# A change to a kernel

A Trainium2 kernel in raw Bass. Each change is traced through the code before it is run; then its result is given, and at the end why.

## The inputs

From the reference program:

~~~python
kernel_name = 'mk_lm_tower_d1_tok_ids1024_r4_3a3f6a'
~~~

The reference program's inputs, by name, type and shape:

~~~text
x: int32 [4, 512]
L0_tok_W: float32 [50257, 256]
L0_attn_Wq: float32 [256, 256]
L0_attn_bq: float32 [256]
L0_attn_Wk: float32 [256, 256]
L0_attn_bk: float32 [256]
L0_attn_Wv: float32 [256, 256]
L0_attn_bv: float32 [256]
L0_attn_Wo: float32 [256, 256]
L0_attn_bo: float32 [256]
L0_ffn_W_qkv: float32 [256, 768]
L0_ffn_b_qkv: float32 [768]
L0_ffn_W_gate: float32 [256, 8]
L0_ffn_b_gate: float32 [8]
L0_ffn_W_experts: float32 [8, 256, 256]
L0_ffn_b_experts: float32 [8, 256]
~~~

## The kernel

This version passes the check below. Parts that the changes do not touch are left out, as marked.

~~~python
from contextlib import ExitStack
import numpy as np
import concourse.bass as bass
from concourse import mybir
F32 = mybir.dt.float32
BF16 = mybir.dt.bfloat16
I32 = mybir.dt.int32
U32 = mybir.dt.uint32
ALU = mybir.AluOpType
ACT = mybir.ActivationFunctionType
AX = mybir.AxisListType
P = 128
B = 4
T = 512
NT = T // P
D = 256
NC = D // P
H = 16
HD = D // H
G = 4
GH = H // G
E = 8
TOP_K = 2
PARTS = 3
PRODUCTS = (((0, 1), (0, 2)), ((1, 0), (1, 1)), ((0, 0), (2, 0)))
THIRDS = len(PRODUCTS)
NB = 2 * THIRDS
SHIFT_ROW = NB * HD
KROWS = SHIFT_ROW + 2
VW = 32
VSTRIDE = 20
VCOLS = (H - 1) * VSTRIDE + VW
UNITS = G * NT
EPS = 1e-5
NEG = -1.0e38
SCALE = float(HD) ** -0.5
TWO_ONES = float(np.array([0x3F803F80], np.uint32).view(np.float32)[0])
LOCAL, FULL = 0, 1
LEAD = (7, 6)
TILES = (2, 4)
MAXIMA = (3, 4)
BANKS = (2, 4)
PV_LAG = (2, 1)
WARM, WARM_X = 6, 17
START_STACK, START_SHIFT = 15, 23
START_HEADS = {21: (0, 1), 22: (2, 3), 23: (4,), 24: (5,), 25: (6,)}
STAGES = ((LOCAL, 0), (LOCAL, 1), (LOCAL, 2), (FULL, 0), (LOCAL, 3), (FULL, 1), (FULL, 2), (FULL, 3))
LAST = len(STAGES) - 1
STAGE = {kb: s for s, kb in enumerate(STAGES)}
START = -1
PREPS = {
    START: (("local", 1, 11), ("local", 0, 0)),
    0: (("local", 1, -16), ("local", 2, 1)),
    1: (("out", 0, 0), ("full", 0, 9)),
    2: (("full", 0, -23), ("out", 1, 0), ("local", 3, 9)),
    3: (("out", 2, 0), ("full", 1, 9)),
    4: (("full", 1, -23), ("full", 2, 1), ("route", 0, 28), ("dense", 2, 32)),
    5: (("route", 0, -4), ("dense", 2, 0), ("out", 3, 0), ("full", 3, 9), ("experts", 0, 36)),
    6: (("full", 3, -23), ("experts", 0, 4), ("dense", 3, 29)),
    7: (("experts", 0, -28), ("dense", 3, -3), ("combine", 0, 2), ("combine", 1, 10)),
}
START_SLOTS, VS_ONES = 27, 5
HALF_SLOTS = 2 * UNITS
X_STEP = (6, 7)
Q_STEPS = {"first": (9, 10, 11, 12), "later": (9, 11, 13, 15)}
V_STEPS = {"first": (13, 14), "second": (14, 16), LOCAL: (10, 12), FULL: (8, 8, 9, 10)}
GATE_STEP, COMB_STEP, EB_STEP = 10, 22, (25, 27)
SPLIT_STEP = 20
BIAS_PRODUCTS = ((0, 0), (0, 1), (0, 2), (1, 0), (1, 1), (2, 0))
AO_STEP, WO_STEP = (2, 6), (8, 9)
GATE_STEPS, DENSE_GATE_STEPS = 16, 12
READ_LATER = ("q", "ex", "dx", "o", "eb", "route")
SPARSE = 2
PAIR_TILES = SPARSE * NT
EXPERT_TILES = 2 * PAIR_TILES + E
TILE_JOBS = EXPERT_TILES // 2
BLOCKS = 2 * NT * 2
ROUTE_STEPS = 13
SCATTER_STEP = 4
DENSE_JOBS = 2 * E
W_RING, X_RING, Y_RING = 5, 3, 2
LOAD_STEP, W_STEP, DENSE_W_STEP, STORE_STEP, ADD_STEP = -5, -3, -4, 4, 6
EX_BEFORE = {2: 0, 0: DENSE_JOBS, 3: DENSE_JOBS + TILE_JOBS}
W_BEFORE = {2: 0, 0: E, 3: E + EXPERT_TILES}
def at(b, per_batch, k):
    return b * per_batch + k
def summed_before(per_stage):
    return [sum(per_stage[STAGES[i][0]] for i in range(s)) for s in range(len(STAGES) + 1)]
ROWS_BEFORE = summed_before([H * n for n in TILES])
MAXIMA_BEFORE = summed_before([H * n for n in MAXIMA])
SCORES_BEFORE = summed_before([UNITS * n for n in BANKS])
V_BEFORE = summed_before([len(V_STEPS[kind]) for kind in (LOCAL, FULL)])
MASKS_BEFORE = summed_before([UNITS, 0])
def window_columns(w):
    if w < 2:
        return (0, P) if w == 0 else (P, 3 * P)
    return (w % 2) * 2 * P, (w % 2 + 1) * 2 * P
def maxima_up_to(s, k):
    return MAXIMA_BEFORE[s] + (k + 1 if STAGES[s][0] == FULL else k + 1 + k // 2 + 1)
def maxima_up_to_row(r):
    s = next(i for i in range(len(STAGES)) if ROWS_BEFORE[i] <= r < ROWS_BEFORE[i + 1])
    return maxima_up_to(s, r - ROWS_BEFORE[s])
def rows_beside(s, u):
    kind = STAGES[s][0]
    head = u + LEAD[kind]
    if head < H:
        return [(s, TILES[kind] * head + i) for i in range(TILES[kind])]
    if s == LAST:
        return []
    after = STAGES[s + 1][0]
    first, end = (-(-TILES[after] * LEAD[after] * (head - H + j) // LEAD[kind]) for j in (0, 1))
    return [(s + 1, k) for k in range(first, end)]
def gate_step_no(b, k):
    return GATE_STEPS * min(b, SPARSE) + DENSE_GATE_STEPS * max(b - SPARSE, 0) + k
def last_bank(n):
    if n < W_BEFORE[0]:
        return 2 * n + 1
    if n < W_BEFORE[3]:
        return EX_BEFORE[0] + (n - W_BEFORE[0]) // 2
    return EX_BEFORE[3] + 2 * (n - W_BEFORE[3]) + 1
def begun(s, t):
    per = BANKS[STAGES[s][0]]
    return SCORES_BEFORE[s] + per * (t // 2) + per // 2 * (t % 2) + 1
def first_rows(t):
    return [(0, TILES[LOCAL] * head + i) for head in START_HEADS.get(t, ()) for i in range(TILES[LOCAL])]
def units_times_v(s, u):
    units = []
    if u == 0 and s > 0:
        units.append((s - 1, UNITS - 1))
    if PV_LAG[STAGES[s][0]] <= u < UNITS:
        units.append((s, u - PV_LAG[STAGES[s][0]]))
    return units
def shift_turned(s, u):
    if u % 4 == 2 and (u < 12 or s < LAST):
        return G * s + u // 4 + 1
    return None
def shift_half(s, u):
    return 1 if u == 14 and FULL in (STAGES[s][0], STAGES[min(s + 1, LAST)][0]) else STAGES[s][0]
def output_turned(s, u):
    kind = STAGES[s][0]
    if u == 1 and s > 0:
        return G * s - 1
    if u % 4 == 2 - kind and u > 4:
        return G * s + u // 4 - 1
    return None
def q_step(p):
    return Q_STEPS["first" if p == 0 else "later"]
def v_step(p):
    return V_STEPS[("first", "second")[p] if p < 2 else STAGES[p][0]]
def prep_jobs(what, b, step):
    jobs = []
    if what in ("local", "full"):
        p = STAGE[(LOCAL, FULL)[what == "full"], b]
        jobs += [("x", p, c) for c in range(NC) if step == X_STEP[c]]
        jobs += [("q", p, i) for i in range(4) if step == q_step(p)[i]]
        jobs += [("v", p, j) for j, first in enumerate(v_step(p)) if step == first]
        if what == "full" and step == COMB_STEP:
            jobs.append(("comb", b, 0))
        if what == "full":
            jobs += [("eb", b, j) for j in range(2) if step == EB_STEP[j]]
    if what == "out":
        jobs += [("ao", b, c) for c in range(NC) if step == AO_STEP[c]]
        jobs += [("wo", b, j) for j in range(2) if step == WO_STEP[j]]
    if what == "route" and step == 0:
        jobs.append(("route", b, 0))
    if what == "experts":
        jobs += [(name, b, i) for name, first in (("xs", 0), ("ex", 2)) for i in range(TILE_JOBS)
                 if step == first + 2 * i]
    if what == "dense":
        jobs += [("dx", b, i) for i in range(DENSE_JOBS) if step == 2 * i]
    return jobs
def half_slot_jobs(s, t):
    if s > START and t < 0:
        s, t = s - 1, (START_SLOTS if s == 0 else HALF_SLOTS) + t
    jobs = [("shift", 0, 0)] if s == START and t == START_SHIFT else []
    if s > START:
        if t % 2 == shift_half(s, t // 2) and shift_turned(s, t // 2) is not None:
            jobs.append(("shift", shift_turned(s, t // 2), 0))
        if t % 2 == 1 and output_turned(s, t // 2) is not None:
            jobs.append(("o", output_turned(s, t // 2), 0))
    for what, b, first in PREPS[s]:
        jobs += prep_jobs(what, b, t - first)
    return [job for job in jobs if job[0] not in READ_LATER] + [job for job in jobs if job[0] in READ_LATER]
def all_jobs():
    jobs = []
    for s in range(START, len(STAGES)):
        jobs += [job for t in range(START_SLOTS if s == START else HALF_SLOTS) for job in half_slot_jobs(s, t)]
    return jobs + [("o", G * len(STAGES) - 1, 0)]
JOBS = all_jobs()
JOB = {job: n for n, job in enumerate(JOBS)}
def tower(nc, x, tok_w, wq, bq, wk, bk, wv, bv, wo, bo, wqkv, bqkv, wg, bg, wexp, bexp, out):
    with ExitStack() as ctx:
        def sb(name, shape, dt=F32):
            return ctx.enter_context(nc.sbuf_tensor(name, shape, dt))
        def sem(name):
            return ctx.enter_context(nc.semaphore(name))
        ids = sb("ids", [P, B * NT], I32)
        h = sb("h", [P, B * NT, D])
        xn_local = sb("xn_local", [P, NT, D])
        xn_full = [sb(f"xn_full{k}", [P, NT, D]) for k in (0, 1)]
        xT_local = sb("xT_local", [P, NC, T])
        xT_full = [sb(f"xT_full{k}", [P, NC, T]) for k in (0, 1)]
        AOT = xT_local
        w_q = sb("w_q", [P, NC, D])
        w_k = sb("w_k", [P, NC, D])
        w_v = sb("w_v", [P, NC, D])
        w_o = sb("w_o", [P, NC, D])
        w_qkv = sb("w_qkv", [P, NC, 3 * D + E])
        w_exp = [w_q, w_k, w_v] + [sb(f"w_exp{k}", [P, NC, D]) for k in range(W_RING - 3)]
        xs = [sb(f"xs{k}", [P, 2, D]) for k in range(X_RING)]
        exp_bias, bias_rest = (xs[k][0:E, 0, :] for k in (1, 2))
        bias_parts = xs[0][0:E, :, :].bitcast(BF16).rearrange("e j n -> e (j n)")[:, 0:PARTS * D]\
            .rearrange("e (a n) -> e a n", a=PARTS)
        xsT = [sb(f"xsT{k}", [P, 2 * NC * P]) for k in (0, 1)]
        ys = [sb(f"ys{k}", [P, 2, D]) for k in range(Y_RING)]
        qk_bias = [sb(f"qk_bias{k}", [P, 2, NC]) for k in (0, 1)]
        v_bias = [sb(f"v_bias{k}", [P, D]) for k in (0, 1)]
        o_bias = sb("o_bias", [P, D])
        gate_bias = sb("gate_bias", [P, E])
        parts = sb("parts", [P, 4, PARTS, T], BF16)
        rest = sb("rest", [P, 2, T])
        QS = [sb(f"QS{k}", [P, H, T], BF16) for k in (0, 1)]
        KS = [sb(f"KS{k}", [P, H, T], BF16) for k in (0, 1)]
        VS = [sb(f"VS{k}", [P, NT, VCOLS]) for k in range(3)]
        prob = sb("prob", [P, 2, GH, T])
        prob_local = prob[:, :, :, :].rearrange("p s i (a w) -> p s a i w", a=2)
        OT = sb("OT", [P, T])
        AO = sb("AO", [P, NT, D])
        AF = AO
        y = [buffer[:, k, :].rearrange("p (k d) -> p k d", k=TOP_K) for buffer in (xT_local, rest)
             for k in (0, 1)] + xs
        neg_max = [sb(f"neg_max{k}", [P, NT, H]) for k in (0, 1)]
        shift = sb("shift", [P, 2, GH, NT], BF16)
        shiftT = sb("shiftT", [2 * GH * NT, P], BF16)
        rden = sb("rden", [P, NT, GH])
        ident = sb("ident", [P, P])
        ident_bf = sb("ident_bf", [P, P], BF16)
        mask_q = sb("mask_q", [P, P], BF16)
        stats = sb("stats", [P, NT, 6])
        mean = sb("mean", [P, NT])
        var = sb("var", [P, NT])
        apart = sb("apart", [P, NT])
        rstd = sb("rstd", [P, NT])
        var_eps = sb("var_eps", [P, NT])
        minus_half = sb("minus_half", [P, NT])
        eps = sb("eps", [P, NT])
        first_exp = sb("first_exp", [P, NT])
        logit = sb("logit", [P, NT, E])
        neg_top = sb("neg_top", [P, NT])
        gexp = sb("gexp", [P, NT, E])
        gden = sb("gden", [P, NT])
        grec = sb("grec", [P, NT])
        above = sb("above", [P, NT, E, E])
        equal = sb("equal", [P, NT, E, E])
        comb_parts = sb("comb_parts", [P, NT, len(BIAS_PRODUCTS), E], BF16)
        comb_rest = sb("comb_rest", [P, NT, E])
        combT = sb("combT", [len(BIAS_PRODUCTS) * E, T], BF16)
        bias_stack = sb("bias_stack", [len(BIAS_PRODUCTS) * E, D], BF16)
        before = sb("before", [P, E, E])
        rank = sb("rank", [P, NT, E])
        chosen = sb("chosen", [P, NT, E])
        comb = [sb(f"comb{k}", [P, NT, E]) for k in (0, 1)]
        sel = sb("sel", [P, PAIR_TILES, E], BF16)
        pick = sb("pick", [P, PAIR_TILES, TOP_K, E])
        picked = sb("picked", [P, PAIR_TILES, TOP_K, E])
        weight = sb("weight", [P, PAIR_TILES, TOP_K])
        tri = sb("tri", [P, P], BF16)
# ... lines 268 to 285 left out
        SC = [ctx.enter_context(nc.psum_tensor(f"SC{i}", [P, T], F32)) for i in (0, 1)]
        ST = [ctx.enter_context(nc.psum_tensor(f"ST{i}", [P, T], F32)) for i in range(3)]
        OB = ctx.enter_context(nc.psum_tensor("OB", [P, T], F32))
        R = [ctx.enter_context(nc.psum_tensor(f"R{i}", [P, T], F32)) for i in (0, 1)]
        x_sorted = nc.dram_tensor("x_sorted", [EXPERT_TILES * P, D], F32).ap()
        y_sorted = nc.dram_tensor("y_sorted", [EXPERT_TILES * P, D], F32).ap()
        scratch = [nc.dram_tensor(f"scratch{s}", [4, HD, PARTS, 8, T], BF16).ap() for s in range(len(STAGES))]
# ... lines 293 to 367 left out
        QK_LOADS, OTHER_LOADS = 9, 10
        STACK_PIECES = 2 * THIRDS
        STACK_LOADS = 16 * STACK_PIECES
        STACK_SLOT = 2
        block = ctx.enter_context(nc.Block())
        def bank_of(job):
            return R[JOB[job] % 2]
        def xT_of(p):
            kind, b = STAGES[p]
            return xT_local if kind == LOCAL else xT_full[b % 2]
        def xn_of(p):
            kind, b = STAGES[p]
            return xn_local if kind == LOCAL or b >= SPARSE else xn_full[b]
        def dense_no(b, e):
            return at(b - SPARSE, E, e)
        def shift_row(s, g, j):
            row = QS[s % 2][SHIFT_ROW + j:SHIFT_ROW + j + 1, g * GH:(g + 1) * GH, :]
            return row.rearrange("o i (t c) -> o (i t) c", c=P)
        def ring_count(n, ring):
            return 16 * (n // ring + 1)
        def stack(queue, p, m, third, of_k, written, groups=(0, 2)):
# ... lines 389 to 394 left out
            part = scratch[p][2 * m + of_k][:, :, n, :].rearrange("r a n t -> r a (n t)")
            first, second = (product[of_k] for product in PRODUCTS[third])
            src = part[:, first:second + 1:second - first] if first < second else \
                part[:, first:first + 1].to_broadcast([HD, 2, part.shape[-1]])
            queue.dma_start((QS, KS)[of_k][p % 2][third:SHIFT_ROW:THIRDS, heads, :].rearrange("r n t -> r (n t)"), src)\
                .then_inc(s_stacked[p % 2][m] if p > 0 else s_first[2 * m + groups[0]], 16)
        @block.sync
        def _(sp):
# ... lines 403 to 422 left out
            def write_parts(p, m):
                for i in (2 * m, 2 * m + 1):
                    for a, s_part in enumerate((s_part1, s_part2, s_part3)):
                        sp.wait_ge(s_part, at(p, 4, i + 1))
                        sp.dma_start(scratch[p][i, :, a].rearrange("r n t -> n r t"), parts[:, i, a, :])\
                            .then_inc(s_written[m], 16)
            def shift_rows(group):
                s, g = group // G, group % G
                sp.wait_ge(s_shT, group + 1)
                for j in range(2):
                    sp.dma_start(shift_row(s, g, j), shiftT[j * GH * NT:(j + 1) * GH * NT, :]).then_inc(s_shrow, 16)
            out_v = out.rearrange("b (w p) d -> b p w d", p=P)
            def write_out(b):
                sp.wait_ge(s_yadd, at(b, G, G))
                if b < SPARSE:
                    sp.wait_ge(s_moe, at(b, 2 * NT, 2 * NT))
                else:
                    sp.wait_ge(s_dense, at(b - SPARSE, NT * E, NT * E))
                sp.dma_start(out_v[b], h[:, b * NT:(b + 1) * NT, :]).then_inc(s_out, 16)
            def write_columns(first, end):
                columns = slice(first * GH * HD, end * GH * HD)
                sp.wait_ge(s_yadd, at(B - 1, G, end))
                sp.dma_start(out_v[B - 1][:, :, columns], h[:, (B - 1) * NT:B * NT, columns]).then_inc(s_out, 16)
            def prep(what, b, step):
                if what in ("local", "full"):
                    p = STAGE[(LOCAL, FULL)[what == "full"], b]
                    if step == q_step(p)[1] + 4:
                        write_parts(p, 0)
                    if step == q_step(p)[3] + 4:
                        write_parts(p, 1)
                if what == "experts":
# ... lines 454 to 462 left out
            def stack_biases():
                sp.wait_ge(s_bias_parts, 4)
                for n, (_, a) in enumerate(BIAS_PRODUCTS):
                    sp.dma_start(bias_stack[n * E:(n + 1) * E, :], bias_parts[:, a, :]).then_inc(s_bias_stack, 16)
            def zero_sorted(j):
                sp.dma_start(x_sorted[j * P:(j + 1) * P, :], ys[0][:, 0, :]).then_inc(s_filled, 16)
            def load_sorted(i):
                if i == 0:
                    for b in range(SPARSE):
                        sp.wait_ge(s_sorted[b], 16 * NT * TOP_K)
                if i >= X_RING:
                    sp.wait_ge(s_xs_ps, i - X_RING + 1)
                sp.dma_start(xs[i % X_RING][:, :, :],
                             x_sorted[2 * i * P:2 * (i + 1) * P, :].rearrange("(j p) d -> p j d", p=P))\
                    .then_inc(s_xs[i % X_RING], 16)
            def store_outputs(i):
                sp.wait_ge(s_ys, i + 1)
                sp.dma_start(y_sorted[2 * i * P:2 * (i + 1) * P, :].rearrange("(j p) d -> p j d", p=P),
                             ys[i % Y_RING][:, :, :]).then_inc(s_stored[i % Y_RING], 16)
            def load_weights(b, e):
                n = W_BEFORE[b] + e
                if n == 0:
                    sp.wait_ge(s_qk_ps, at(STAGE[LOCAL, B - 1], 4, 4))
                    sp.wait_ge(s_v_ps, V_BEFORE[STAGE[LOCAL, B - 1] + 1])
                if n >= W_RING:
                    sp.wait_ge(s_ex_ps, last_bank(n - W_RING) + 1)
                sp.dma_start(w_exp[n % W_RING][:, :, :], wexp[e].rearrange("(c p) n -> p c n", p=P))\
                    .then_inc(s_w_dense[dense_no(b, e) % W_RING], 16)
            for t in range(START_SLOTS):
                for what, b, first in PREPS[START]:
                    prep(what, b, t - first)
                    for m in range(2):
                        if b == 0 and t - first == q_step(0)[2 * m + 1] + 4:
                            for g in range(2):
                                for third in range(THIRDS):
# ... lines 498 to 530 left out
        def _(pool):
# ... lines 532 to 537 left out
            def gather(b, first=0, end=NT):
                for t in range(b * NT + first, b * NT + end):
                    pool.indirect_dma_start(
                        h[:, t, :], None, tok_w,
                        bass.IndirectOffsetOnAxis(ap=ids[:, t:t + 1].bitcast(U32), axis=0),
                    ).then_inc(s_rows[b], 16)
            pool.wait_ge(s_ids, 16)
            gather(0)
            pool.wait_ge(s_zero, 6)
            for m in (ident, ident_bf):
                pool.affine_select(out=m[:, :], in_=m[:, :], compare_op=ALU.not_equal, fill=1.0, base=0,
                                   pattern=[[-1, P]], channel_multiplier=1).then_inc(s_const, 1)
            pool.affine_select(out=mask_q[:, :], in_=mask_q[:, :], compare_op=ALU.is_ge, fill=NEG, base=0,
                               pattern=[[-1, P]], channel_multiplier=1).then_inc(s_const, 1)
            pool.affine_select(out=before[:, :, :], in_=before[:, :, :], compare_op=ALU.is_gt, fill=0.0,
                               base=0, pattern=[[1, E], [-1, E]], channel_multiplier=0).then_inc(s_const, 1)
            gather(1, 0, NT // 2)
            def expert_constants():
                pool.iota(tile_int[:, :], [[1, EXPERT_TILES]], base=0, channel_multiplier=0).then_inc(s_iota, 1)
                pool.iota(row_int[:, :], [[0, 1]], base=0, channel_multiplier=1).then_inc(s_iota, 1)
                pool.memset(ys[0][:, 0, :], 0.0).then_inc(s_iota, 1)
                pool.memset(ones_bf[:, :], 1.0).then_inc(s_no, 1)
                pool.wait_ge(s_iota, 3)
                pool.tensor_copy(tile_no[:, :], tile_int[:, :]).then_inc(s_no, 1)
                pool.tensor_copy(row_no[:, :], row_int[:, :]).then_inc(s_no, 1)
                pool.wait_ge(s_no, 3)
                pool.tensor_scalar(tile_slot[:, :], tile_no[:, :], float(P), None, ALU.mult).then_inc(s_no, 1)
                pool.affine_select(out=tri[:, :], in_=ones_bf[:, :], compare_op=ALU.is_gt, fill=0.0, base=0,
                                   pattern=[[1, P]], channel_multiplier=-1).then_inc(s_no, 1)
            def sort_rows(n):
                b, t, k = n // (NT * TOP_K), n // TOP_K % NT, n % TOP_K
                if n == 0:
                    pool.wait_ge(s_filled, 16 * EXPERT_TILES)
                    pool.wait_ge(s_route, 8)
                pool.indirect_dma_start(
                    x_sorted, bass.IndirectOffsetOnAxis(ap=slots[:, b * NT + t, k:k + 1].bitcast(U32), axis=0),
                    xn_of(STAGE[FULL, b])[:, t, :], None).then_inc(s_sorted[b], 16)
            def gather_weights(j):
                n = W_BEFORE[0] + j
                if j == 0:
                    pool.wait_ge(s_route, 13)
                pool.wait_ge(s_ex_ps, last_bank(n - W_RING) + 1)
                pool.indirect_dma_start(
                    w_exp[n % W_RING][:, :, :].rearrange("p c n -> p (c n)"), None,
                    wexp.rearrange("e (p c) n -> (e p) (c n)", c=NC),
                    bass.IndirectOffsetOnAxis(ap=w_rows[:, j:j + 1].bitcast(U32), axis=0),
                ).then_inc(s_w_exp[j % W_RING], 16)
            def gather_output(n, k):
                if n == 0 and k == 0:
                    p = STAGE[FULL, B - 1]
                    pool.wait_ge(s_wo_ps, at(B - 1, 2, 2))
                    pool.wait_ge(s_part2, at(p, 4, 4))
                    pool.wait_ge(s_xs_ps, TILE_JOBS)
                    for j in range(Y_RING):
                        pool.wait_ge(s_stored[j], ring_count(TILE_JOBS - Y_RING + j, Y_RING))
                if n >= len(y) and k == 0:
                    pool.wait_ge(s_moe, 2 * (n - len(y) + 1))
                pool.indirect_dma_start(
                    y[n % len(y)][:, k, :], None, y_sorted,
                    bass.IndirectOffsetOnAxis(ap=slots[:, n, k:k + 1].bitcast(U32), axis=0),
                ).then_inc(s_y[n % len(y)], 16)
            def inv_std(p):
                pool.wait_ge(s_mv, at(p, 2, 2))
                pool.tensor_tensor(var_eps[:, :], var[:, :], eps[:, :], ALU.add).then_inc(s_eps, 1)
                pool.wait_ge(s_eps, p + 1)
                pool.tensor_tensor(rstd[:, :], var_eps[:, :], minus_half[:, :], ALU.pow).then_inc(s_rstd, 1)
            def third_part(p, i):
                pool.wait_ge(s_part2, at(p, 4, i + 1))
                pool.tensor_tensor(parts[:, i, 2, :], rest[:, i % 2, :], parts[:, i, 1, :],
                                   ALU.subtract).then_inc(s_part3, 1)
            def add_bo(b):
                pool.wait_ge(s_xn, at(STAGE[LOCAL, b], NT, NT))
                for t in range(NT):
                    pool.tensor_tensor(h[:, b * NT + t, :], h[:, b * NT + t, :], o_bias[:, :], ALU.add)\
                        .then_inc(s_hb, 1)
            def mask(s, u):
                pool.wait_ge(s_prob, SCORES_BEFORE[s] + BANKS[LOCAL] * (u + 1))
                own = prob_local[:, u % 2, u // 2 % 2, :, 0:P]
                pool.affine_select(out=own, in_=own, compare_op=ALU.is_ge, fill=0.0, base=0,
                                   pattern=[[0, GH], [1, P]], channel_multiplier=-1).then_inc(s_masked, 1)
            def split_biases():
                pool.wait_ge(s_w2, 16 * OTHER_LOADS)
                pool.tensor_copy(bias_parts[:, 0, :], exp_bias).then_inc(s_bias_parts, 1)
                pool.wait_ge(s_bias_parts, 1)
                pool.tensor_tensor(bias_rest, exp_bias, bias_parts[:, 0, :], ALU.subtract)\
                    .then_inc(s_bias_parts, 1)
                pool.wait_ge(s_bias_parts, 2)
                pool.tensor_copy(bias_parts[:, 1, :], bias_rest).then_inc(s_bias_parts, 1)
                pool.wait_ge(s_bias_parts, 3)
                pool.tensor_tensor(bias_parts[:, 2, :], bias_rest, bias_parts[:, 1, :], ALU.subtract)\
                    .then_inc(s_bias_parts, 1)
            def split_comb(b):
                n = at(b, 4, 0)
                pool.wait_ge(s_comb, b + 1)
                if b > 0:
                    pool.wait_ge(s_comb_ps, b)
                rows = comb[b % 2][:, :, :]
                pool.tensor_copy(comb_parts[:, :, 0:3, :], rows.unsqueeze(2).to_broadcast([P, NT, 3, E]))\
                    .then_inc(s_comb_parts, 1)
                pool.wait_ge(s_comb_parts, n + 1)
                pool.tensor_tensor(comb_rest[:, :, :], rows, comb_parts[:, :, 0, :], ALU.subtract)\
                    .then_inc(s_comb_parts, 1)
                pool.wait_ge(s_comb_parts, n + 2)
                pool.tensor_copy(comb_parts[:, :, 3:5, :], comb_rest[:, :, :].unsqueeze(2).to_broadcast([P, NT, 2, E]))\
                    .then_inc(s_comb_parts, 1)
                pool.wait_ge(s_comb_parts, n + 3)
                pool.tensor_tensor(comb_parts[:, :, 5, :], comb_rest[:, :, :], comb_parts[:, :, 3, :], ALU.subtract)\
                    .then_inc(s_comb_parts, 1)
            def add_attention(b, g):
                pool.wait_ge(s_norm, G * STAGE[FULL, b] + g + 1)
                pool.wait_ge(s_yb, at(b, 2, 2))
                if b >= SPARSE:
                    pool.wait_ge(s_dense, at(b - SPARSE, NT * E, NT * E))
                columns = slice(g * GH * HD, (g + 1) * GH * HD)
                rows = h[:, b * NT:(b + 1) * NT, columns]
                pool.tensor_tensor(rows, rows, AF[:, :, columns], ALU.add).then_inc(s_yadd, 1)
            def prep(what, b, step):
                if what in ("local", "full"):
                    p = STAGE[(LOCAL, FULL)[what == "full"], b]
                    if step == (3 if p == 1 else 1):
                        inv_std(p)
                    for i in range(4):
                        if step == q_step(p)[i] + 3:
                            third_part(p, i)
                    if what == "local" and step == (26 if p == 0 else q_step(p)[3] + 4):
                        add_bo(b)
                    if what == "full" and step == SPLIT_STEP:
                        split_comb(b)
                if what == "route":
                    for n in range(PAIR_TILES * TOP_K):
                        if step == SCATTER_STEP + n:
                            sort_rows(n)
                if what == "experts":
                    for j in range(EXPERT_TILES):
                        if step == W_STEP + j:
                            gather_weights(j)
                if what == "combine":
                    for n in range(NT * TOP_K):
                        if step == n:
                            gather_output(b * NT + n // TOP_K, n % TOP_K)
            for t in range(START_SLOTS):
                if t == 2:
                    gather(1, NT // 2, NT)
                if t == 17:
                    gather(2)
                if t == 18:
                    expert_constants()
                for what, b, first in PREPS[START]:
                    prep(what, b, t - first)
                if t == 16:
                    pool.wait_ge(s_w, 16 * QK_LOADS)
            for s in range(len(STAGES)):
                kind, b = STAGES[s]
                for u in range(UNITS):
                    if kind == LOCAL:
                        mask(s, u)
                    if (s, u) == (0, 4):
                        gather(3)
                    if (s, u) == (0, 12):
                        split_biases()
                    for t in (2 * u, 2 * u + 1):
                        if s >= STAGE[LOCAL, B - 1]:
                            pool.wait_ge(s_st_ps, begun(s, t))
                        for what, c, first in PREPS[s]:
                            prep(what, c, t - first)
                    group = output_turned(s, u)
                    if group is not None and group < G * LAST and STAGES[group // G][0] == FULL:
                        add_attention(STAGES[group // G][1], group % G)
                    if s == LAST and u >= UNITS - G + 1:
                        add_attention(B - 1, u - (UNITS - G + 1))
        @block.scalar
        def _(act):
            def first_part(p, i):
                kind = STAGES[p][0]
                act.wait_ge(s_qk_ps, at(p, 4, i + 1))
                if p > 0:
                    act.wait_ge(s_written[i // 2], 32 * PARTS * p)
                act.activation(parts[:, i, 0, :], bank_of(("q", p, i))[:, :], ACT.Identity,
                               bias=qk_bias[kind][:, i % 2, i // 2:i // 2 + 1]).then_inc(s_part1, 1)
            def second_part(p, i):
                act.wait_ge(s_rest, at(p, 4, i + 1))
                act.copy(parts[:, i, 1, :], rest[:, i % 2, :]).then_inc(s_part2, 1)
            def copy_x(p, c):
                kind, b = STAGES[p]
                act.wait_ge(s_x_ps, at(p, NC, c + 1))
                if kind == FULL and b > 1:
                    act.wait_ge(s_qk_ps, at(STAGE[FULL, b - 2], 4, 4))
                    act.wait_ge(s_v_ps, V_BEFORE[STAGE[FULL, b - 2] + 1])
                if kind == LOCAL and b == 3:
                    act.wait_ge(s_wo_ps, at(1, 2, 2))
                elif kind == LOCAL and b > 0:
                    act.wait_ge(s_qk_ps, at(p, 4, 0))
                act.copy(xT_of(p)[:, c, :], bank_of(("x", p, c))[:, :]).then_inc(s_xT, 1)
            def copy_AO(b, c):
                act.wait_ge(s_ao_ps, at(b, NC, c + 1))
                if b in (0, 2):
                    act.wait_ge(s_qk_ps, at(STAGE[LOCAL, b // 2 + 2], 4, 4))
                else:
                    act.wait_ge(s_wo_ps, at(b, 2, 0))
                act.copy(AOT[:, c, :], bank_of(("ao", b, c))[:, :]).then_inc(s_ao, 1)
            def copy_sorted(i):
                act.wait_ge(s_xs_ps, i + 1)
                if i >= 2:
                    act.wait_ge(s_ex_ps, EX_BEFORE[0] + i - 1)
                act.copy(xsT[i % 2][:, :], bank_of(("xs", 0, i))[:, :]).then_inc(s_xsT, 1)
            def copy_shift(group):
                act.wait_ge(s_shT_ps, group + 1)
                if group > 0:
                    act.wait_ge(s_shrow, 32 * group)
                turned = bank_of(("shift", group, 0))[:, :].bitcast(BF16)
                act.copy(shiftT[:, :], turned[0:2 * GH * NT, 0:P]).then_inc(s_shT, 1)
            def copy_OT(group):
                act.wait_ge(s_pv, NT * (group + 1))
                if group > 0:
                    act.wait_ge(s_OT_ps, group)
                act.copy(OT[:, :], OB[:, :]).then_inc(s_OT, 1)
            def exps(s, u, e):
                kind = STAGES[s][0]
                n = SCORES_BEFORE[s] + BANKS[kind] * u + e
                unit = s * UNITS + u
                if e == 0:
                    of_local = kind == LOCAL and not (u < 2 and s > 0 and STAGES[s - 1][0] == FULL)
                    behind = 4 if of_local else 2
                    if unit >= behind:
                        act.wait_ge(s_pv, unit - behind + 1)
                act.wait_ge(s_st_ps, n + 1)
                src = ST[n % 3]
                if kind == FULL:
                    act.activation(prob[:, u % 2, e, :], src[:, :], ACT.Exp, scale=SCALE).then_inc(s_prob, 1)
                else:
                    w = 2 * P if u % NT < NT - 1 else P
                    act.activation(prob_local[:, u % 2, u // 2 % 2, 2 * e:2 * e + 2, 0:w],
                                   src[:, :].rearrange("p (i w) -> p i w", i=2)[:, :, 0:w],
                                   ACT.Exp, scale=SCALE).then_inc(s_prob, 1)
            def prep(what, b, step):
                if what in ("local", "full"):
                    p = STAGE[(LOCAL, FULL)[what == "full"], b]
                    for c in range(NC):
                        if step == X_STEP[c]:
                            copy_x(p, c)
                    if what == "full" and step == GATE_STEP + 1:
                        act.wait_ge(s_gs, gate_step_no(b, 6))
                        act.activation(gexp[:, :, :], logit[:, :, :], ACT.Exp).then_inc(s_gexp, 1)
                    for i in range(4):
                        if step == q_step(p)[i] + (1 if p == 0 else 2):
                            second_part(p, i)
                    for i in range(4):
                        if step == q_step(p)[i]:
                            first_part(p, i)
                    if what == "full" and step == COMB_STEP:
# ... lines 788 to 802 left out
            act.wait_ge(s_w, 16 * QK_LOADS)
            for t in range(START_SLOTS):
                if t == START_STACK:
                    for third in range(THIRDS):
                        stack(act, 0, 0, third, 1, 1, groups=(0, 1))
                if t == START_SHIFT:
                    copy_shift(0)
                    act.wait_ge(s_shT, 1)
# ... lines 811 to 837 left out
        def _(dve):
            def row_stats(p, t):
                kind, b = STAGES[p]
                if t == 0 and kind == LOCAL:
                    dve.wait_ge(s_rows[b], 16 * NT)
                elif t == 0:
                    dve.wait_ge(s_h2, at(b, 2, 2))
                dve.bn_stats(stats[:, t, :], h[:, b * NT + t, :]).then_inc(s_stats, 1)
# ... lines 846 to 858 left out
            def norm_apply(p, t):
                kind, b = STAGES[p]
                if t == 0:
                    dve.wait_ge(s_rstd, p + 1)
                    if p > 0:
                        dve.wait_ge(s_x_ps, at(p, NC, 0))
                dve.tensor_scalar(xn_of(p)[:, t, :], h[:, b * NT + t, :], mean[:, t:t + 1], rstd[:, t:t + 1],
                                  ALU.subtract, ALU.mult).then_inc(s_xn, 1)
            def leave_rest(p, i):
                kind = STAGES[p][0]
                dve.wait_ge(s_part1, at(p, 4, i + 1))
                if 4 * p + i >= 2:
                    dve.wait_ge(s_part3, at(p, 4, i - 1))
                dve.scalar_tensor_tensor(out=rest[:, i % 2, :], in0=bank_of(("q", p, i))[:, :],
                                         scalar=qk_bias[kind][:, i % 2, i // 2:i // 2 + 1],
                                         in1=parts[:, i, 0, :], op0=ALU.add, op1=ALU.subtract)\
                    .then_inc(s_rest, 1)
# ... lines 876 to 888 left out
            def maxima(s, k):
# ... lines 890 to 906 left out
                if (k + 1) % (n * GH) == 0:
# ... lines 908 to 911 left out
                    if group > 0:
                        dve.wait_ge(s_shT_ps, group)
                    first, second = (shift[:, j, :, :].rearrange("p i t -> p t i") for j in (0, 1))
                    dve.tensor_copy(first, own).then_inc(s_sh1, 1)
                    dve.wait_ge(s_sh1, group + 1)
                    dve.tensor_tensor(second, own, first, ALU.subtract).then_inc(s_sh, 1)
            def attention_before(s, g):
                if s > 0:
                    kind, b = STAGES[s - 1]
                    if kind == FULL:
                        dve.wait_ge(s_yadd, at(b, G, g + 1))
                    else:
                        dve.wait_ge(s_ao_ps, at(b, NC, g // 2 + 1))
# ... lines 925 to 938 left out
            def add_projected(b, j):
                dve.wait_ge(s_hb, at(b, NT, NT))
                dve.wait_ge(s_wo_ps, at(b, 2, j + 1))
                rows = h[:, b * NT + 2 * j:b * NT + 2 * j + 2, :]
                dve.tensor_tensor(rows, bank_of(("wo", b, j))[:, :].rearrange("p (t n) -> p t n", t=2), rows,
                                  ALU.add).then_inc(s_h2, 1)
            def gate_step(b, ins, k):
                ins.then_inc(s_gs, 1)
                dve.wait_ge(s_gs, gate_step_no(b, k))
            def gate_logits(b):
                dve.wait_ge(s_gs, gate_step_no(b, NT))
                gate_step(b, dve.tensor_reduce(neg_top[:, :], logit[:, :, :], AX.X, ALU.max, negate=True), 5)
                gate_step(b, dve.tensor_tensor(logit[:, :, :], logit[:, :, :],
                                               neg_top[:, :].unsqueeze(2).to_broadcast([P, NT, E]), ALU.add), 6)
# ... lines 953 to 986 left out
            def route_step(ins, k):
                ins.then_inc(s_route, 1)
                dve.wait_ge(s_route, k)
# ... lines 990 to 1003 left out
            def row_slots():
                route_step(dve.tensor_tensor(
                    picked[:, :, :, :], pick[:, :, :, :],
                    position[:, :, :].unsqueeze(2).to_broadcast([P, PAIR_TILES, TOP_K, E]), ALU.mult), 6)
                route_step(dve.tensor_reduce(slot_f[:, :, :], picked[:, :, :, :], AX.X, ALU.add), 7)
                route_step(dve.tensor_copy(slots[:, :, :], slot_f[:, :, :]), 8)
            def tile_experts():
                route_step(dve.tensor_tensor(ends[:, :], base[:, :], blocks[:, :], ALU.add), 9)
                route_step(dve.tensor_tensor(
                    ended[:, :, :], ends[:, :].unsqueeze(1).to_broadcast([P, EXPERT_TILES, E]),
                    tile_no[:, :].unsqueeze(2).to_broadcast([P, EXPERT_TILES, E]), ALU.is_le), 10)
                route_step(dve.tensor_reduce(tile_expert[:, :], ended[:, :, :], AX.X, ALU.add), 11)
                route_step(dve.tensor_scalar(tile_row[:, :], tile_expert[:, :], E - 1.0, float(P), ALU.min,
                                                ALU.mult), 12)
                route_step(dve.tensor_scalar(w_rows[:, :], tile_row[:, :], row_no[:, 0:1], None, ALU.add), 13)
            def add_biases(b, j):
                dve.wait_ge(s_eb_ps, at(b, 2, j + 1))
                rows = h[:, b * NT + 2 * j:b * NT + 2 * j + 2, :]
                dve.tensor_tensor(rows, bank_of(("eb", b, j))[:, :].rearrange("p (t n) -> p t n", t=2), rows,
                                  ALU.add).then_inc(s_yb, 1)
            def keep_outputs(i):
                dve.wait_ge(s_ex_ps, EX_BEFORE[0] + i + 1)
                if i == 0:
                    dve.wait_ge(s_filled, 16 * EXPERT_TILES)
                if i >= Y_RING:
                    dve.wait_ge(s_stored[i % Y_RING], ring_count(i - Y_RING, Y_RING))
                dve.tensor_copy(ys[i % Y_RING][:, :, :],
                                bank_of(("ex", 0, i))[:, :].rearrange("p (j d) -> p j d", j=2)).then_inc(s_ys, 1)
# ... lines 1032 to 1056 left out
            def prep(what, b, step):
                if what in ("local", "full"):
                    p = STAGE[(LOCAL, FULL)[what == "full"], b]
                    if step in (0, 1):
# ... lines 1061 to 1088 left out
            def half_slot(s, t, rows):
                for name, of, i in half_slot_jobs(s, t - 1):
                    if name == "q":
                        leave_rest(of, i)
                    if name == "o":
                        normalise(of)
                    if name == "eb":
                        add_biases(of, i)
                    if name == "ex":
                        keep_outputs(i)
                    if name == "dx":
                        add_expert(of, i)
                    if name == "route":
                        expert_blocks()
                for step in rows:
                    maxima(*step)
                for what, b, first in PREPS[s]:
                    prep(what, b, t - first)
            def set_ones(k):
                dve.memset(KS[k][SHIFT_ROW:KROWS, :, :].bitcast(F32), TWO_ONES).then_inc(s_ones, 1)
            for k in range(2):
                set_ones(k)
            for t in range(START_SLOTS):
                half_slot(START, t, first_rows(t))
                if t == VS_ONES:
                    for v in VS:
                        dve.memset(v[:, :, :], 1.0).then_inc(s_ones, 1)
# ... lines 1116 to 1134 left out
        def _(pe):
            def claim(job):
# ... lines 1137 to 1167 left out
                return bank_of(job)
            def keep_warm(n):
                for _ in range(n):
                    pe.matmul(OB[:, 0:D], ident[:, :], w_q[:, 0, :], start=True, stop=True)
            def turn_x(p, c):
                bank = claim(("x", p, c))
                for t in range(NT):
                    pe.wait_ge(s_xn, at(p, NT, t + 1))
                    mm = pe.transpose(bank[:, t * P:(t + 1) * P], xn_of(p)[:, t, c * P:(c + 1) * P], ident[:, :])
                mm.then_inc(s_x_ps, 1)
# ... lines 1178 to 1203 left out
            def turn_comb(b):
                turned = claim(("comb", b, 0))[:, :].bitcast(BF16)
                pe.wait_ge(s_comb_parts, at(b, 4, 4))
                for t in range(NT):
                    mm = pe.transpose(turned[0:len(BIAS_PRODUCTS) * E, t * P:(t + 1) * P],
                                      comb_parts[:, t, :, :].rearrange("p n e -> p (n e)"), ident_bf[:, :])
                mm.then_inc(s_comb_ps, 1)
            def expert_bias(b, j):
                bank = claim(("eb", b, j))
                pe.wait_ge(s_combT, b + 1)
                if b == 0:
                    pe.wait_ge(s_bias_stack, 16 * len(BIAS_PRODUCTS))
                for t in (2 * j, 2 * j + 1):
                    mm = pe.matmul(bank[:, (t % 2) * D:(t % 2 + 1) * D], combT[:, t * P:(t + 1) * P], bias_stack[:, :],
                                   start=True, stop=True)
                mm.then_inc(s_eb_ps, 1)
            def turn_AO(b, c):
                bank = claim(("ao", b, c))
                pe.wait_ge(s_norm, G * STAGE[LOCAL, b] + 2 * (c + 1))
                for t in range(NT):
                    mm = pe.transpose(bank[:, t * P:(t + 1) * P], AO[:, t, c * P:(c + 1) * P], ident[:, :])
                mm.then_inc(s_ao_ps, 1)
# ... lines 1226 to 1281 left out
            def turn_shift(group):
                turned = claim(("shift", group, 0))[:, :].bitcast(BF16)
                pe.wait_ge(s_sh, group + 1)
                pe.transpose(turned[0:2 * GH * NT, 0:P], shift[:, :, :, :].rearrange("p j i t -> p (j i t)"),
                             ident_bf[:, :]).then_inc(s_shT_ps, 1)
            def turn_O(group):
                bank = claim(("o", group, 0))
                pe.wait_ge(s_OT, group + 1)
                for t in range(NT):
                    mm = pe.transpose(bank[:, t * P:(t + 1) * P], OT[:, t * P:(t + 1) * P], ident[:, :])
                mm.then_inc(s_OT_ps, 1)
            def half_slot(s, t, rows):
                rows = list(rows)
                def between():
                    while rows:
                        row_scores(*rows.pop(0))
                for n, (name, of, i) in enumerate(half_slot_jobs(s, t)):
                    if n == 2:
                        between()
                    if name == "shift":
                        turn_shift(of)
                    if name == "o":
                        turn_O(of)
                    if name == "x":
                        turn_x(of, i)
                    if name == "q":
                        project_qk(of, i, between)
                    if name == "v":
                        project_v(of, i, between)
                    if name == "ao":
                        turn_AO(of, i)
                    if name == "wo":
                        project_out(of, i, between)
                    if name == "comb":
                        turn_comb(of)
                    if name == "eb":
                        expert_bias(of, i)
                    if name == "route":
                        count_rows()
                    if name == "xs":
                        turn_sorted(i)
                    if name == "ex":
                        expert(i, between)
                    if name == "dx":
                        dense_expert(of, i, between)
                between()
            def row_scores(s, k):
                kind = STAGES[s][0]
                n = TILES[kind]
                head, i = k // n, k % n
                r = ROWS_BEFORE[s] + k
                if r >= 2:
                    pe.wait_ge(s_max, maxima_up_to_row(r - 2))
                if s == 0 and head % GH == 0 and i == 0:
                    pe.wait_ge(s_first[head // GH], STACK_LOADS)
                if s > 0 and head % 8 == 0 and i == 0:
                    pe.wait_ge(s_stacked[s % 2][head // 8], STACK_LOADS * ((s + 1) // 2))
                bank, Q, K = SC[r % 2], QS[s % 2], KS[s % 2]
                if kind == FULL:
                    pe.matmul(bank[:, :], Q[0:SHIFT_ROW, head, i * P:(i + 1) * P], K[0:SHIFT_ROW, head, :],
                              start=True, stop=True).then_inc(s_sc_ps, 1)
                    return
                for w in (2 * i, 2 * i + 1):
                    first, last = window_columns(w)
                    pe.matmul(bank[:, first:last], Q[0:SHIFT_ROW, head, w * P:(w + 1) * P],
                              K[0:SHIFT_ROW, head, max(w - 1, 0) * P:(w + 1) * P],
                              start=(w % 2 == 0), stop=False, skip_group_check=True)
                own = bank[:, :].rearrange("p (w k) -> p w k", w=2)[:, :, (i > 0) * P:((i > 0) + 1) * P]
                pe.matmul(own, ident_bf[:, :], mask_q[:, :].unsqueeze(1).to_broadcast([P, 2, P]), start=False,
                          stop=True, skip_group_check=True).then_inc(s_sc_ps, 1)
            def scores(s, u, e):
                kind = STAGES[s][0]
                g, kt = u // NT, u % NT
                n = SCORES_BEFORE[s] + BANKS[kind] * u + e
                if kt == 0 and e == 0:
                    pe.wait_ge(s_shrow, 32 * (G * s + g + 1))
                if n >= 3:
                    pe.wait_ge(s_prob, n - 2)
                keys, bank, Q, K = slice(kt * P, (kt + 1) * P), ST[n % 3], QS[s % 2], KS[s % 2]
                if kind == FULL:
                    mm = pe.matmul(bank[:, :], K[0:KROWS, g * GH + e, keys], Q[0:KROWS, g * GH + e, :],
                                   start=True, stop=True)
                else:
                    w = 2 * P if kt < NT - 1 else P
                    for i in range(2):
                        head = g * GH + 2 * e + i
                        mm = pe.matmul(bank[:, i * 2 * P:i * 2 * P + w], K[0:KROWS, head, keys],
                                       Q[0:KROWS, head, kt * P:kt * P + w], start=(i == 0), stop=(i == 1),
                                       skip_group_check=True)
                mm.then_inc(s_st_ps, 1)
            def times_v(s, u):
                kind = STAGES[s][0]
                g, kt = u // NT, u % NT
                if kind == LOCAL:
                    pe.wait_ge(s_masked, MASKS_BEFORE[s] + u + 1)
                else:
                    pe.wait_ge(s_prob, SCORES_BEFORE[s] + BANKS[FULL] * (u + 1))
                if kind == FULL and u < NT or u in (0, 2):
                    pe.wait_ge(s_v, V_BEFORE[s] + (u if kind == FULL else u // 2) + 1)
                if kt == 0 and G * s + g > 0:
                    pe.wait_ge(s_OT, G * s + g)
                w = 2 * P if kt < NT - 1 else P
                columns = slice(0, T) if kind == FULL else slice(kt * P, kt * P + w)
                for i in range(GH):
                    p_of = prob[:, u % 2, i, :] if kind == FULL else prob_local[:, u % 2, u // 2 % 2, i, 0:w]
                    v = (g * GH + i) * VSTRIDE
                    mm = pe.matmul(OB[VW * i:VW * (i + 1), columns], VS[s % 3][:, kt, v:v + VW], p_of,
                                   start=(kt == 0), stop=(kt == NT - 1), skip_group_check=True)
                mm.then_inc(s_pv, 1)
            def slot(s, u):
                kind = STAGES[s][0]
                rows = rows_beside(s, u)
                quarters = [rows[i * len(rows) // 4:(i + 1) * len(rows) // 4] for i in range(4)]
                per = BANKS[kind] // 2
                for e in range(per):
                    scores(s, u, e)
                for step in quarters[0]:
                    row_scores(*step)
                half_slot(s, 2 * u, quarters[1])
                for e in range(per, 2 * per):
                    scores(s, u, e)
                for step in quarters[2]:
                    row_scores(*step)
                for step in units_times_v(s, u):
                    times_v(*step)
                half_slot(s, 2 * u + 1, quarters[3])
                if kind == LOCAL and u == UNITS - 1:
                    times_v(s, u - 1)
            pe.wait_ge(s_const, 4)
            pe.wait_ge(s_w, 16 * QK_LOADS)
            keep_warm(WARM)
            for t in range(START_SLOTS):
                if t == WARM_X:
                    keep_warm(2)
                half_slot(START, t, first_rows(t))
            keep_warm(2)
            pe.wait_ge(s_ones, 5)
            pe.wait_ge(s_w2, 16 * OTHER_LOADS)
            for s in range(len(STAGES)):
                for u in range(UNITS):
                    slot(s, u)
            times_v(LAST, UNITS - 1)
            turn_O(G * len(STAGES) - 1)
_INS = ['x', 'L0_tok_W', 'L0_attn_Wq', 'L0_attn_bq', 'L0_attn_Wk', 'L0_attn_bk', 'L0_attn_Wv', 'L0_attn_bv',
        'L0_attn_Wo', 'L0_attn_bo', 'L0_ffn_W_qkv', 'L0_ffn_b_qkv', 'L0_ffn_W_gate', 'L0_ffn_b_gate',
        'L0_ffn_W_experts', 'L0_ffn_b_experts']
def kernel(**inputs):
    import concourse.bacc as bacc
    from concourse.bass_utils import run_bass_kernel_spmd
    nc = bacc.Bacc("TRN2", target_bir_lowering=False, num_devices=1)
    arrays, args = {}, []
    for name in _INS:
        a = np.asarray(inputs[name])
        if name == 'x':
            a = a.reshape(B * NT, P).T
        a = np.ascontiguousarray(a)
        arrays[f"in_{name}"] = a
        args.append(nc.dram_tensor(f"in_{name}", a.shape, mybir.dt.from_np(a.dtype), kind="ExternalInput").ap())
    out = nc.dram_tensor("out", (B, T, D), F32, kind="ExternalOutput").ap()
    tower(nc, *args, out)
    result = run_bass_kernel_spmd(nc, [arrays], core_ids=[0])
    return result.results[0]["out"]
~~~

## The check

Each version is built for the chip and then run in the instruction-level simulator with its race detector on. The run must end, and the outputs must be finite and agree with the reference within bounds. A version can fail by a data race, a semaphore race, a deadlock, NaN or inf, wrong values, a read of memory that it has not written, or a refusal by the build. The simulator fills memory that was never written with NaN and refuses most reads of bytes that still belong to an earlier tile.

## Change 1, to the kernel above

~~~diff
--- before.py
+++ after.py
@@ -42,15 +42,15 @@
 BANKS = (2, 4)
 PV_LAG = (2, 1)
 WARM, WARM_X = 6, 17
-START_STACK, START_SHIFT = 15, 23
-START_HEADS = {21: (0, 1), 22: (2, 3), 23: (4,), 24: (5,), 25: (6,)}
+START_STACK, START_SHIFT = 15, 24
+START_HEADS = {20: (0,), 21: (1,), 22: (2,), 23: (3,), 24: (4,), 25: (5, 6)}
 STAGES = ((LOCAL, 0), (LOCAL, 1), (LOCAL, 2), (FULL, 0), (LOCAL, 3), (FULL, 1), (FULL, 2), (FULL, 3))
 LAST = len(STAGES) - 1
 STAGE = {kb: s for s, kb in enumerate(STAGES)}
 START = -1
 PREPS = {
     START: (("local", 1, 11), ("local", 0, 0)),
-    0: (("local", 1, -16), ("local", 2, 1)),
+    0: (("local", 1, -15), ("local", 2, 1)),
     1: (("out", 0, 0), ("full", 0, 9)),
     2: (("full", 0, -23), ("out", 1, 0), ("local", 3, 9)),
     3: (("out", 2, 0), ("full", 1, 9)),
@@ -59,11 +59,11 @@
     6: (("full", 3, -23), ("experts", 0, 4), ("dense", 3, 29)),
     7: (("experts", 0, -28), ("dense", 3, -3), ("combine", 0, 2), ("combine", 1, 10)),
 }
-START_SLOTS, VS_ONES = 27, 5
+START_SLOTS, VS_ONES = 26, 5
 HALF_SLOTS = 2 * UNITS
 X_STEP = (6, 7)
-Q_STEPS = {"first": (9, 10, 11, 12), "later": (9, 11, 13, 15)}
-V_STEPS = {"first": (13, 14), "second": (14, 16), LOCAL: (10, 12), FULL: (8, 8, 9, 10)}
+Q_STEPS = {"first": (9, 10, 11, 12), "second": (10, 11, 14, 16), "later": (9, 11, 13, 15)}
+V_STEPS = {"first": (13, 14), "second": (19, 21), LOCAL: (10, 12), FULL: (8, 8, 9, 10)}
 GATE_STEP, COMB_STEP, EB_STEP = 10, 22, (25, 27)
 SPLIT_STEP = 20
 BIAS_PRODUCTS = ((0, 0), (0, 1), (0, 2), (1, 0), (1, 1), (2, 0))
@@ -144,7 +144,7 @@
         return G * s + u // 4 - 1
     return None
 def q_step(p):
-    return Q_STEPS["first" if p == 0 else "later"]
+    return Q_STEPS[("first", "second")[p] if p < 2 else "later"]
 def v_step(p):
     return V_STEPS[("first", "second")[p] if p < 2 else STAGES[p][0]]
 def prep_jobs(what, b, step):
@@ -659,7 +659,7 @@
                     for i in range(4):
                         if step == q_step(p)[i] + 3:
                             third_part(p, i)
-                    if what == "local" and step == (26 if p == 0 else q_step(p)[3] + 4):
+                    if what == "local" and step == (24 if p == 0 else q_step(p)[3] + 4):
                         add_bo(b)
                     if what == "full" and step == SPLIT_STEP:
                         split_comb(b)
@@ -1414,7 +1414,6 @@
                 if t == WARM_X:
                     keep_warm(2)
                 half_slot(START, t, first_rows(t))
-            keep_warm(2)
             pe.wait_ge(s_ones, 5)
             pe.wait_ge(s_w2, 16 * OTHER_LOADS)
             for s in range(len(STAGES)):
~~~

### Trace

1. The hunks in order.
- `START_SHIFT` goes from 23 to 24, and `START_HEADS` is spread over slots 20 to 25. This touches job ("shift", 0, 0), `first_rows`, banks SC, R and `neg_max`.
- `PREPS[0]` continues ("local", 1) at -15 instead of -16.
- `START_SLOTS` goes from 27 to 26, and `Q_STEPS` gains "second" (10, 11, 14, 16). `V_STEPS["second"]` becomes (19, 21).
- `q_step(p)` returns "second" for p = 1.
- On the Pool queue, `add_bo` for p = 0 moves from step 26 to 24.
- On the PE queue, the last `keep_warm(2)` (writes OB) is removed.

2. Does the split of ("local", 1) stay continuous? In START, step = t - 11 with t up to 25, so steps run to 14. In stage 0, first = -15 gives step = t + 15, so t = 0 is step 15. Before the change, t = 26 was step 15 and stage 0 began at 16. No step is lost or repeated. For negative t, `half_slot_jobs` maps (0, -1) to (START, 26 - 1 = 25), the last START slot, which is consistent.

3. Jobs of p = 1 by slot. X_STEP 6, 7 gives START t = 17, 18. The q steps 10, 11, 14 give t = 21, 22, 25; step 16 falls in stage 0 at t = 1. The v steps 19, 21 give stage 0 t = 4, 6. For p = 0: x at 6, 7; q at 9 to 12; v at 13, 14. Shift 0 is at t = 24. JOBS is generated from the same functions, so the R banks follow it: x0 0, x1 1, q0 to q3 0, 1, 0, 1, v 0, 1, x(1) 0, 1, q(1,0) 0, q(1,1) 1, shift 0, q(1,2) 1. Stage 0 then continues from bank 0. The release waits inside `claim` are partly left out, so whether it follows arbitrary job kinds cannot be read. It takes a job, and previously shift also sat between other jobs.

4. Is every consumer of q(1, i) still after its producer on its own queue? DVE `leave_rest` runs through `half_slot_jobs(s, t - 1)`, one slot after PE: t = 22, 23, and for q2 (START 25) at stage 0 t = 0; q3 at stage 0 t = 2. Act `first_part` is at step == q_step(p)[i], `second_part` at +2: steps 12, 13, 16, 18. Pool `third_part` at +3: 13, 14, 17, 19. SP `write_parts(p, 0)` is at step 11 + 4 = 15, and `write_parts(p, 1)` at 20. Steps 15 and up are in stage 0. The order over i is monotone everywhere.

5. Does reuse of `rest[:, i % 2]` form a cycle? `leave_rest(1, 2)` waits `dve.wait_ge(s_part3, at(p, 4, i - 1))` = 5, that is third_part(1, 0), Pool step 13 = START t 24. DVE reaches it at stage 0 t = 0. third_part(1,0) needs second_part(1,0) at step 12 (t = 23), which needs leave_rest(1,0) at DVE t = 22. leave_rest(1,3) waits for 6, third_part(1,1) at step 14, t = 25. All earlier. For q(1,0) itself: `4*p+i >= 2` waits for s_part3 3, third_part(0,2) at step 14. No circle.

6. The scratch writes of p = 1: `first_part` waits `s_written[i // 2], 32 * PARTS * p` = 96 for p = 1. Those come from write_parts(0, 0) at SP step 10 + 4 = 14 and write_parts(0, 1) at step 12 + 4 = 16. First_part(1,0) is on Act at t = 21, first_part(1,2) at t = 25. SP's part of these needs third_part(0,3), Pool t = 15. None of that depends on a later Act slot.

7. SP's start loop runs over `range(START_SLOTS)` and triggers stacks at steps 14 and 16 for b == 0; both lie under 26. Where p = 1 stacks are issued is left out (498 to 530). They are keyed on something not visible; write_parts(1, 1) moved from step 15 + 4 = 19 to 20, stage 0 t = 5. A stack for m = 1 that is issued at a fixed slot on SP before t = 5 would wait on s_written ahead of its write on the same queue. These lines are unseen, so no failure can be asserted.

8. Pool `add_bo(0)`: step 24 of ("local", 0, 0) is START t = 24. With START_SLOTS = 26, the old 26 would have been dropped, since PREPS[0] has no continuation for ("local", 0). 24 is reached. It waits `s_xn` >= at(0, NT, NT) = 4: norm_apply(0) is long done. It writes h of batch 0 while DVE's normalisation reads of h are complete by that wait. `add_projected(0)` waits `s_hb` 4. In Pool, t = 24 also has third_part(1, 0) in PREPS order: ("local", 1) first, then ("local", 0). No conflict. add_bo(1): step 16 + 4 = 20, stage 0 t = 5; it waits s_xn 8, and s_hb order 0 then 1 holds.

9. First-row maxima. DVE `half_slot(START, t, first_rows(t))` and PE use the same dictionary, heads 0 to 6 in order, rows 0 to 13. LEAD[LOCAL] = 7, so `rows_beside(0, 0)` starts with head 7. No head is missing. PE waits for maxima of row r - 2, DVE for s_sc_ps of its own row. At t = 20, head 0 waits `s_first[0]` at STACK_LOADS = 96, stacks issued by t = 16 or so on SP and at t = START_STACK = 15 on Act. Does the Act stack of groups (0,1) come before? Yes, at t = 15. Head 4 at t = 24 waits `s_first[1]`; its issuer lies partly in left-out lines, and before it was waited at t = 23.

10. Shift 0 at t = 24 needs `s_sh` 1, produced when `(k + 1) % (n * GH) == 0`, k = 7, head 3 of the local stage: START t = 23 on DVE. Formerly heads 2, 3 were at 22 with shift at 23. PE at t = 24: `half_slot_jobs` for START lists shift first, n = 0, so `turn_shift(0)` runs before head 4's `between()`. It waits for DVE maxima of t = 23, whose row scores PE issued in t = 23. DVE before that maximum at t = 23 does leave_rest(1,1) for PE's t = 22 q(1,1). Fine. Act at t = 24 runs `copy_shift(0)`, then `act.wait_ge(s_shT, 1)` and unseen lines.

11. Act around it: does PE at t ≤ 24 wait for an Act action at t ≥ 24? The shift uses bank 0 after q(1,0), released by leave_rest(1,0) (DVE t = 22) and first_part(1,0) (Act t = 21). q(1,2) at t = 25 uses bank 1 after q(1,1): DVE t = 23, Act t = 22. The next job uses bank 0 after shift: Act copy_shift at t = 24. Stage 0's ("q",1,3) at t = 1 claims it. Also ("shift", 1, 0) is at `shift_turned(0, 2)`, t = 4 + shift_half. In stage 0 t = 4 is u = 2: shift 1, plus v(1, 0) from step 19. Same-slot order: shift first, v after; DVE `maxima` group 1 is head 7 (u = 0). Both get consecutive banks. ("local", 2, 1) x at t = 7, 8; v(1,1) at t = 6. q(2,0) at t = 10, after v(1,1).

12. Overlap of xT_local: `copy_x(2, c)` waits `s_qk_ps` at(2, 4, 0) = 8, which means all q of p = 1. It does not wait for s_v_ps. Is v(1) finished reading xT_local before? copy_x also waits `s_x_ps` 2·2 + c + 1, incremented by PE's `turn_x(2, c)`, at stage 0 t = 7 and 8 (steps 6, 7 with first = 1). v(1,0) at t = 4 and v(1,1) at t = 6 precede turn_x(2, 0) on PE's queue. The Trainium skill's tensor engine page states that MATMULs start and complete in program order, so turn_x's increment covers those matmuls' reads. The margin is one slot: v(1,1) at 6, x(2,0) at 7.

13. `xn_local` for p = 2: norm_apply(2, 0) waits `s_x_ps` at(2, NC, 0) = 4, both turn_x(1). Unaffected. w_v and VS[1] are only written by p = 1; times_v(1) waits `s_v` by V_BEFORE[1], first needed in stage 1. The store_v slot is tied to v_step in left-out code.

14. `parts` between p = 1 and p = 2: first_part(2, 0) at step 9 = stage 0 t = 10 waits s_written[0] 192; write_parts(1,0) is at t = 0. first_part(2,2) at step 13 = t = 14 needs write_parts(1,1), t = 5. No reversal.

15. Removed `keep_warm(2)`: it wrote OB with `start=True, stop=True`, and the first times_v uses `start=(kt == 0)`, whose flag clears the bits. No semaphore hung on those matmuls. The previous WARM_X calls stay; slot 17 < 26.

16. Other fixed START slots: Pool t = 2, 17, 18 and 16, VS_ONES 5, all below 26. Pool `gather(2)` unchanged. Half-slot shift to PE's `scores(0,0,0)` waits `s_shrow` 32, which comes from the Act queue after `copy_shift(0)` at `START_SHIFT`, in left-out lines.

17. Weighing: no circle was found among the printed waits, and the riskiest access is the xT_local overwrite for p = 2, now close after v(1, 1), closed by `act.wait_ge(s_x_ps, at(p, NC, c + 1))` with PE order. The residual risk is a hang in the unprinted SP stack schedule. The forecast is a pass.

Verdict before the run: it passes the check (chance of passing: 77 in 100).

### Result

The version passed the check. It also gave the right result on a Trainium2 chip.

## Why change 1 passed

A near version deadlocked:

~~~text
DeadlockException: Deadlock detected!
simulate(): machine quiescent with 9 timeline(s) still parked — deadlock:
  Core 0: DVE is stuck at I-4180 (EventSemaphore, just before kernel.py:943): bo_added (Sem150) is 12 and must be >= 16. Everything found on this core that adds to it has run; PL I-1113 (TensorTensor, kernel.py:611) is the last in program order.
  Core 0: PL is stuck at I-1278 (RegisterMove, just before kernel.py:572): transposed_scores (Sem142) is 212 and must be >= 213. PE I-7366 (Matmult, kernel.py:1362) would add 1, but comes 6 instructions after I-7358, where PE is stuck; 171 more instructions would add to it.
[cut]
~~~

From that version to this one:

~~~diff
--- before.py
+++ after.py
@@ -660,5 +660,5 @@
                         if step == q_step(p)[i] + 3:
                             third_part(p, i)
-                    if what == "local" and step == (26 if p == 0 else q_step(p)[3] + 4):
+                    if what == "local" and step == (24 if p == 0 else q_step(p)[3] + 4):
                         add_bo(b)
                     if what == "full" and step == SPLIT_STEP:
~~~

The easiest place to break is the shorter START loop. `START_SLOTS` falls from 27 to 26, so `t` ends at 25. `("local", 0, 0)` stands only in `PREPS[START]`, so a step past 25 is simply never reached. The Pool call is kept by `if what == "local" and step == (24 if p == 0 else q_step(p)[3] + 4)`: step 24 is slot 24, and it runs.

The near version left 26 there. With `t - 0` at most 25, `add_bo(0)` never runs, and its four increments of `s_hb` (one per `t` in `range(NT)`) are missing. Batches 1 to 3 give 12. The message shows exactly that: `bo_added` (likely `s_hb`) "is 12 and must be >= 16", the value of `at(3, NT, NT)` in `add_projected`. Earlier waits for 4, 8 and 12 could be met by later batches' increments, so only the last batch stopped. Pool parked at 213, which is `begun(5, 10)`, behind PE; that is likely a consequence. In the kernel before the change, 27 slots made step 26 the last one. The deciding rule comes from the code; the message confirms it.

The trace in hindsight. The forecast was right. Step 8 decided it: "the old 26 would have been dropped, since PREPS[0] has no continuation", and the near version's message confirms the dropped call. Recomputed, a sentence of step 13 is false: it says that `w_v` and `VS[1]` are only written by p = 1. `times_v` reads `VS[s % 3]`, so `VS[1]` also serves stages 4 and 7, and the `memset` over `VS` writes it too; `w_v` is `w_exp[2]`, which the expert weights later overwrite. The forecast did not rest on it. Step 17 names the `xT_local` overwrite as riskiest, while the near version failed on the `add_bo` slot that step 8 had closed. Steps 3, 7, 9, 13 and 16 rest on left-out lines (`claim`, the SP stack schedule, the issuer behind `s_first[1]`, the `store_v` slot, the issuer behind `s_shrow` 32); the pass settles that none of these hangs or races in the simulator, and the chip run gave the right result.

To carry over. When a slot loop is shortened, list every action keyed to a fixed step of a job that has no continuation in the next stage, and check that each step is still below the new end; a dropped action can show only at the last cumulative wait on its semaphore.
